# A change to a kernel

A Trainium2 kernel in raw Bass. Each change is traced through the code before it is run; then its result is given, and at the end why.

## The inputs

From the reference program:

~~~python
kernel_name = 'mk_vit_tower_cls_d1_tok_img768_r4_720362'
~~~

The reference program's inputs, by name, type and shape:

~~~text
x: float32 [16, 3, 96, 96]
cls_tok: float32 [1, 1, 192]
L0_tok_W_emb: float32 [768, 192]
L0_tok_b_emb: float32 [192]
L0_tok_pos_embedding: float32 [1, 37, 192]
L0_tok_cls_token: float32 [1, 1, 192]
L0_attn_qkv_w: float32 [576, 192]
L0_attn_out_w: float32 [192, 192]
L0_attn_anchor_q: float32 [1, 12, 192]
L0_attn_w_local: float32 []
L0_attn_w_stride: float32 []
L0_attn_w_global: float32 []
L0_ffn_Wg: float32 [192, 8]
L0_ffn_W1: float32 [8, 192, 768]
L0_ffn_b1: float32 [8, 768]
L0_ffn_W2: float32 [8, 768, 192]
L0_ffn_b2: float32 [8, 192]
~~~

## The kernel

This version passes the check below. Parts that the changes do not touch are left out, as marked.

~~~python
from contextlib import ExitStack
import numpy as np
# ... lines 3 to 9 stand in the diff
ACT = mybir.ActivationFunctionType
AX = mybir.AxisListType
IMAGES = 16
CH, SIDE, PATCH = 3, 96, 16
GRID = SIDE // PATCH
D = 192
SEQ = GRID * GRID + 2
TOK = IMAGES * SEQ
PER = 3
GTOK = PER * SEQ
GROUPS = -(-IMAGES // PER)
# ... lines 21 to 25 left out
TW = 2 * HD
# ... lines 27 to 30 left out
KCH = CH * PATCH * PATCH // 128
E, DF = 8, 768
FCH = DF // 128
TOP = 2
SLOTS = 128
REGION = -(-TOK // SLOTS)
EXTRA = (TOP * TOK - 1) // SLOTS
# ... lines 38 to 53 stand in the diff
ROWS = IMAGES * GRID
def group(g):
    n = min(PER, IMAGES - PER * g)
# ... lines 57 to 77 left out
_at = 0
# ... lines 79 to 85 stand in the diff
        p, n = CONSTS[name]
# ... lines 87 to 108 left out
    put("number", np.concatenate([np.arange(128)[:, None] + np.arange(GROUPS) * GTOK,
                                  np.arange(128)[:, None] + TOK], 1))
    put("repeat", np.arange(SEQ)[:, None] == (np.arange(GTOK) % SEQ)[None, :])
# ... lines 112 to 123 stand in the diff
                return stack.enter_context(nc.sbuf_tensor(name, shape, dt))
            return sb
        def sem(name):
            return ctx.enter_context(nc.semaphore(name))
# ... lines 128 to 134 stand in the diff
        rstd = sb("rstd", [GTOK, GROUPS])
        epsv = sb("epsv", [GTOK, 2])
        shift = sb("shift", [GTOK, GROUPS, 2])
        ones = sb("ones", [128, 256])
        lead = sb("lead", [1, 1])
        row = sb("row", [GTOK, GROUPS, TOP, ROW])
        blank = sb("blank", [SLOTS, ROW])
# ... lines 142 to 148 stand in the diff
        logit = sb("logit", [GTOK, GROUPS, E])
# ... lines 150 to 153 left out
        both = sb("both", [GTOK, GROUPS, E])
        run = sb("run", [GTOK, GROUPS + 1, E])
        pick = sb("pick", [GTOK, TOP, E])
# ... lines 157 to 168 stand in the diff
        aqT = sb("aqT", [HA, 2, HH, HD])
# ... lines 170 to 184 left out
        sb = pool(emb)
        ximg = sb("ximg", [ROWS, CH, PATCH, SIDE])
        xr = sb("xr", [ROWS, GRID, CH * PATCH, PATCH])
        qkvw = sb("qkvw", [HALF, 6, D])
# ... lines 189 to 195 stand in the diff
        qkexp = sb("qkexp", [GTOK, 2 * D])
# ... lines 197 to 210 left out
        w2_ahead.close()
# ... lines 212 to 218 stand in the diff
        full = sb("full", [1, E, REGION - 1])
        tiles = sb("tiles", [1, 4, E])
# ... lines 221 to 233 stand in the diff
        ident = const("ident")
        blk = const("blk")
# ... lines 236 to 241 left out
        before = const("before")
        ident_in = sem("ident_in")
        consts_in = sem("consts_in")
# ... lines 245 to 250 left out
        wv_in = sem("wv_in")
# ... lines 252 to 262 stand in the diff
        added = sem("added")
        xs_in = [sem(f"xs_in{i}") for i in range(NS)]
        out_done = sem("out_done")
# ... lines 266 to 284 left out
        pe_counts = sem("pe_counts")
        pe_combine_turned = sem("pe_combine_turned")
# ... lines 287 to 293 stand in the diff
        dv_eps = sem("dv_eps")
        dv_posb_zero = sem("dv_posb_zero")
        dv_class_zero = sem("dv_class_zero")
# ... lines 297 to 315 left out
        dv_combine = sem("dv_combine")
# ... lines 317 to 326 stand in the diff
        ac_anchor_exp = sem("ac_anchor_exp")
# ... lines 328 to 344 left out
        ac_heads = sem("ac_heads")
# ... lines 346 to 370 stand in the diff
        def image_rows(c, wh):
# ... lines 372 to 375 left out
        def turned(u):
            return ps[u % 4][:, 0:3 * ROWS].rearrange("p (w i b) -> p w i b", w=3, b=IMAGES)
        def xhat_bank(g):
# ... lines 379 to 385 stand in the diff
            engine.wait_ge(pe_weights_turned, 6)
# ... lines 387 to 392 stand in the diff
        def _(sp):
            for c in range(CH):
                if c == CH - 1:
                    sp.dma_start(wemb[:], w_emb.rearrange("(k p) c -> p k c", p=128)).then_inc(wemb_in, 16)
# ... lines 397 to 403 stand in the diff
            sp.dma_start(posb[1:2, :], cls0.rearrange("a b d -> (a b) d")).then_inc(pos_in, 16)
            sp.dma_start(posb[2:SEQ, :], b_emb.partition_broadcast(SEQ - 2)).then_inc(pos_in, 16)
# ... lines 406 to 408 left out
            sp.dma_start(b2s[:], b2).then_inc(wg_in, 16)
# ... lines 410 to 441 stand in the diff
                    source = sent[j * REGION]
                else:
# ... lines 444 to 473 stand in the diff
                for _ in range(count):
                    pe.matmul(bank[:, 0:128], ones[:, 0:128], ones[:, 0:128], start=True, stop=True)
# ... lines 476 to 478 left out
            def turn_patches(k):
                for wh in range(2):
# ... lines 481 to 487 left out
                    for w in range(3):
                        last = pe.transpose(ps[u % 4][:, w * ROWS:(w + 1) * ROWS],
                                            xr[:, 3 * wh + w, 8 * k:8 * k + 8, :].rearrange("p y x -> p (y x)"),
                                            ident[0:ROWS, 0:ROWS])
# ... lines 492 to 498 stand in the diff
            def first_parts(k):
                if k == 0:
                    pe.wait_ge(wemb_in, 16)
                    pe.wait_ge(dv_class_zero, 1)
# ... lines 503 to 515 left out
            pe.wait_ge(consts_in, 16)
# ... lines 517 to 551 left out
            def xhat_turn(g):
                t0, n, _ = group(g)
# ... lines 554 to 567 left out
            def project_qkv(g):
                t0, n, _ = group(g)
# ... lines 570 to 588 left out
            def project_out(g):
                t0, n, _ = group(g)
# ... lines 591 to 595 left out
            def outputs(g, i):
                t0, n, imgs = group(g)
# ... lines 598 to 611 left out
                for kind in range(2):
                    for b in range(imgs):
                        cols = slice(b * SEQ, (b + 1) * SEQ)
                        for r in range(PAIRS):
                            rows = slice(TW * r, TW * (r + 1))
# ... lines 617 to 621 left out
            def key_sums(g):
                t0, n, _ = group(g)
# ... lines 624 to 632 left out
            def turn_keys(g):
                t0, n, imgs = group(g)
# ... lines 635 to 641 left out
            def turn_queries(g):
                t0, n, imgs = group(g)
# ... lines 644 to 659 left out
            def through_anchors(g):
                t0, n, imgs = group(g)
# ... lines 662 to 687 left out
            def scores(g, i):
                t0, n, _ = group(g)
# ... lines 690 to 700 left out
                for r in range(PAIRS):
                    rows = slice(TW * r, TW * (r + 1))
# ... lines 703 to 705 left out
            def from_anchors(g):
                t0, n, _ = group(g)
# ... lines 708 to 712 left out
            def x2_turn(g):
                t0, n, _ = group(g)
# ... lines 715 to 722 left out
            def logits(g):
                t0, n, _ = group(g)
# ... lines 725 to 729 left out
            def places(g):
                t0, n, _ = group(g)
# ... lines 732 to 747 left out
            def output_biases(gs):
# ... lines 749 to 754 left out
                for g in gs:
                    t0, n, _ = group(g)
                    pe.matmul(ps[(6, 7, 4)[g // 2]][0:n, (g % 2) * 256:(g % 2) * 256 + D], cT[:, t0:t0 + n], b2s[:],
                              start=True, stop=True).then_inc(pe_out_bias, 1)
            for t in range(GROUPS + 5):
# ... lines 760 to 812 left out
                if t == 0:
                    turn_anchors()
# ... lines 815 to 820 stand in the diff
            pe.matmul(ps[0][0:1, 0:E], ones[0:GTOK, 0:1], run[:, GROUPS, :], start=True, stop=True).then_inc(pe_counts, 1)
            output_biases(range(4))
# ... lines 823 to 907 stand in the diff
            def link(ins):
                links[0] += 1
                ins.then_inc(dv, 1)
# ... lines 911 to 917 stand in the diff
            ve.memset(wT[HALF:HALF + 1, 0, 0:2 * D], 1.0).then_inc(dv_row_ones, 1)
            ve.wait_ge(dv_class_zero, 1)
            def anchor_features():
# ... lines 921 to 923 left out
                ve.scalar_tensor_tensor(anc[3][:], anc[0][:], 0.0, anc[2][:], ALU.max, ALU.add).then_inc(dv_anchors, 1)
# ... lines 925 to 932 left out
            def blend_from_largest():
                ve.wait_ge(wv_in, 48)
                link(ve.tensor_reduce(wv[:, 3:4], wv[:, 0:3], AX.X, ALU.max))
                ve.tensor_scalar(wvn[:, 0:3], wv[:, 0:3], wv[:, 3:4], None, ALU.subtract).then_inc(dv_band_diff, 1)
# ... lines 937 to 960 left out
            def features(g):
                t0, n, _ = group(g)
# ... lines 963 to 968 left out
            def scaled_queries(g):
                t0, n, _ = group(g)
# ... lines 971 to 985 left out
            def over_anchors(g):
                t0, n, imgs = group(g)
# ... lines 988 to 1005 left out
            def windows(g, i):
                t0, n, _ = group(g)
# ... lines 1008 to 1012 left out
            def residual(g):
                t0, n, _ = group(g)
# ... lines 1015 to 1137 left out
# ... lines 1138 to 1157 stand in the diff
            link(ve.tensor_reduce(count, full[:], AX.X, ALU.add))
            link(ve.tensor_tensor(ge[:, 0, 0:E, :], count.unsqueeze(1).broadcast_to([1, E, E]),
# ... lines 1160 to 1166 left out
            link(ve.tensor_reduce(tabf[:], ge[:], AX.X, ALU.add))
            link(ve.tensor_tensor(tabf[:, 1, :], tabf[:, 1, :], number[:, :, 0], ALU.add))
# ... lines 1169 to 1201 stand in the diff
            for c in range(CH):
# ... lines 1203 to 1207 left out
            ac.wait_ge(dv_class_zero, 1)
            for c in range(CH):
                ac.wait_ge(x_in[c], 16 * GRID)
                ac.activation(patch_rows(c, 1), image_rows(c, 1), ACT.Copy).then_inc(ac_patch_rows, 1)
                for k in (2 * c, 2 * c + 1):
                    ac.wait_ge(pe_patch_turned, 2 * k + 2)
                    ac.activation(patches_of(1, k), turned(2 * k + 1), ACT.Copy).then_inc(ac_patches, 1)
# ... lines 1215 to 1218 left out
            ac.activation(hbase[:], ps[5][0:GTOK, 0:D], ACT.Copy).then_inc(ac_base, 1)
            ac.wait_ge(dv_eps, 2)
            def root(g, layer):
                t0, n, _ = group(g)
# ... lines 1223 to 1234 left out
            def xhat_out(g):
                t0, n, _ = group(g)
# ... lines 1237 to 1259 left out
            def heads_out(g):
                t0, n, _ = group(g)
# ... lines 1262 to 1266 left out
            def spread(g):
                t0, n, imgs = group(g)
                ac.wait_ge(pe_queries_turned, 2 * g + 1)
                if g >= 2:
                    ac.wait_ge(pe_scores, 2 * (g - 1))
                turned_q = ps[2][0:HALF, 0:2 * GTOK].rearrange("p (i t) -> p i t", i=2)[:, :, 0:n]
                for a in range(2):
                    ins = ac.activation(qlb[:, g % 2, :, a, 0:n], turned_q, ACT.Copy, scale=parity[:, a:a + 1])
                ins.then_inc(ac_local_queries, 1)
                if g >= 2:
                    ac.wait_ge(pe_heads, g - 1)
                ac.activation(qx[:, g % 2, 0, :, 0:n], halves_of(ps[2][0:HALF, 2 * GTOK:4 * GTOK], n), ACT.Copy).then_inc(ac_strided_queries, 1)
                ac.wait_ge(pe_queries_turned, 2 * g + 2)
                if g >= 2:
                    ac.wait_ge(pe_on_anchors, g - 1)
                ac.activation(qgT[:, g % 2, :, 0:n],
                              ps[1][0:HALF, 0:2 * GTOK].rearrange("p (i t) -> p i t", i=2)[:, :, 0:n], ACT.Copy).then_inc(ac_global_queries, 1)
            def weight(g):
                t0, n, _ = group(g)
                ac.wait_ge(dv_top, g + 1)
                ac.activation(share[0:n, g, 0:1], top[0:n, g, 0:1], ACT.Exp, bias=top[0:n, g, 1:2],
                              scale=-1.0).then_inc(ac_weight_exp, 1)
            def x2_out(g):
                t0, n, _ = group(g)
# ... lines 1291 to 1293 left out
                ac.activation(x2T[:, g % 2, :, 0:n],
                              ps[1][0:HALF, 0:2 * GTOK].rearrange("p (i t) -> p i t", i=2)[:, :, 0:n],
                              ACT.Copy).then_inc(ac_x2_turned, 1)
            patches_over(ac)
            def combine_out(c):
# ... lines 1299 to 1307 stand in the diff
                    ac.wait_ge(pe_keys_turned, t)
                    if t - 1 >= 3:
                        ac.wait_ge(pe_scores, 2 * (t - 3))
                    ac.activation(kT[:, (t - 1) % 3, :, 0:n + imgs],
                                  ps[3][0:HALF, 0:2 * (GTOK + PER)].rearrange("p (i t) -> p i t", i=2)[:, :, 0:n + imgs], ACT.Copy).then_inc(ac_keys_turned, 1)
# ... lines 1313 to 1320 left out
                if t == GROUPS + 3:
# ... lines 1322 to 1331 stand in the diff
                    weight(GROUPS - 1)
                if 0 <= t - 5 < GROUPS - 2:
                    x2_out(t - 5)
                if 0 <= t - 3 < GROUPS:
                    g = t - 3
                    t0, n, imgs = group(g)
# ... lines 1338 to 1340 left out
                    ac.activation(qx[:, g % 2, 1, :, 0:n], halves_of(ps[0][0:HALF, 0:2 * GTOK], n), ACT.Copy).then_inc(ac_from_anchors, 1)
                if 0 <= t - 6 < GROUPS - 3:
                    weight(t - 6)
                if t < GROUPS:
                    t0, n, _ = group(t)
# ... lines 1346 to 1348 left out
                    ac.activation(qkexp[0:n, :], ps[2][0:n, 0:2 * D], ACT.Exp, bias=epsv[0:n, 1:2]).then_inc(ac_exp, 1)
# ... lines 1350 to 1352 left out
                    ac.activation(vtok[0:n, t % 3, :], ps[3][0:n, 0:D], ACT.Copy).then_inc(ac_v, 1)
# ... lines 1354 to 1358 left out
                if t + 3 < GROUPS:
# ... lines 1360 to 1401 stand in the diff
            for k, w in enumerate((w_loc, w_str, w_glo)):
                po.dma_start(wv[:, k:k + 1], w.partition_broadcast(GTOK)).then_inc(wv_in, 16)
            for i in range(2):
                po.dma_start(anc[0][:, i, :], anchor_q.rearrange("o a (b d) -> (o a b) d", d=HD)[i * HA:(i + 1) * HA, :]).then_inc(anc_in, 16)
            def link(ins, signal=gp):
                linked[id(signal)] = linked.get(id(signal), 0) + 1
                ins.then_inc(signal, 1)
                po.wait_ge(signal, linked[id(signal)])
            po.wait_ge(dv_anchors, 2)
            po.wait_ge(consts_in, 16)
            for i in range(2):
                link(po.tensor_tensor(aqT[:, i], anc[3][:, i, :].unsqueeze(1).broadcast_to([HA, HH, HD]),
                                      ablk.rearrange("p (a d) -> p a d", d=HD), ALU.mult), gp_anchors)
# ... lines 1415 to 1430 stand in the diff
                link(po.tensor_copy(row[0:n, g, :, D:WIDE], row[0:n, g, 0, HEAD:D].unsqueeze(1).broadcast_to([n, TOP, TAIL])))
                link(po.tensor_copy(row[0:n, g, 1, 0:D], row[0:n, g, 0, 0:D]), gp_row)
            def scatter(g):
                n = group(g)[1]
                po.wait_ge(dv_row, g + 1)
# ... lines 1436 to 1440 left out
            for g in range(GROUPS):
                t0, n, imgs = group(g)
                if g >= 4:
                    copy_row(g - 4)
                po.wait_ge(ac_v, g + 1)
                if g >= 2:
                    po.wait_ge(pe_keys_values, g - 1)
# ... lines 1448 to 1456 left out
                if g >= 2:
                    po.wait_ge(pe_heads, g - 1)
# ... lines 1459 to 1462 left out
            po.wait_ge(sent_blank, 16)
# ... lines 1464 to 1470 left out
            copy_row(5)
# ... lines 1472 to 1484 stand in the diff
def kernel(**inputs):
# ... lines 1486 to 1499 left out
~~~

## The check

Each version is built for the chip and then run in the instruction-level simulator with its race detector on. The run must end, and the outputs must be finite and agree with the reference within bounds. A version can fail by a data race, a semaphore race, a deadlock, NaN or inf, wrong values, a read of memory that it has not written, or a refusal by the build. The simulator fills memory that was never written with NaN and refuses most reads of bytes that still belong to an earlier tile. The race detector takes semaphore waits and drains, with what follows from them, as order. Queue order serves between TensorE's matmuls and transposes, except in the row-tile case below; on another engine it does not order a compute instruction's write after an earlier compute instruction's read, whatever the distance. It also counts as data races, when nothing orders them, two engines on one PSUM bank and 32-partition quadrant, reads included; two matmuls from different row tiles of one tiling mode into one bank and quadrant; and two Pool instructions in which different Q7 cores both read or both write the same 16 partitions, the cores being counted from each operand's start partition. A wait on an engine's compute instruction covers its earlier compute instructions. Most reads of SBUF or PSUM bytes last written under another tensor's name are refused, padding included.

## Change 1, to the kernel above

~~~diff
--- before.py
+++ after.py
@@ -3,7 +3,6 @@
 import concourse.bass as bass
 from concourse import mybir
 F32 = mybir.dt.float32
-F32R = mybir.dt.float32r
 I32 = mybir.dt.int32
 U32 = mybir.dt.uint32
 ALU = mybir.AluOpType
@@ -38,16 +37,16 @@
 TILES = E + EXTRA
 EMPTY = E * REGION
 PASS = DF // 2
-AHEAD = 4
+FH = FCH // 2
 WARM = 30
 HEAD = 128
 TAIL = D - HEAD
 WIDE = D + TAIL
 ROW = WIDE + 2
 DIRECT = GROUPS - 3
-REPEATS = ((0, 1, 2), (3, 4, 5), (6, 7))
-BIAS_LO = 96
-END = BIAS_LO + 1
+SPREAD = 2
+NY = 4
+BLOCKS = -(-TOK // 128)
 NS = 6
 EPS_LN = 1e-5
 EPS_DEN = 1e-6
@@ -79,7 +78,8 @@
 for _n, (_p, _c) in CONSTS.items():
     OFF[_n] = _at
     _at += _c
-CONST_COLS = _at
+LOADED = _at
+CONST_COLS = _at + TOK
 def constants():
     c = np.zeros((128, CONST_COLS), np.float32)
     def put(name, a):
@@ -112,12 +112,12 @@
     put("expert", e)
     put("full", e[:, None] * REGION * SLOTS + np.arange(1, REGION)[None, :] * SLOTS)
     put("tile", np.broadcast_to(np.arange(EXTRA)[:, None], (EXTRA, E)))
+    c[:, LOADED:] = np.arange(TOK)
     return c
 def build(nc, x, cls_tok, w_emb, b_emb, pos_emb, cls0, qkv_w, out_w, anchor_q, w_loc, w_str, w_glo,
           wg, w1, b1, w2, b2, consts, out):
     sent = nc.dram_tensor("sent", (EMPTY + 1, SLOTS, ROW), F32).ap()
     sums = nc.dram_tensor("sums", (TOK + SLOTS, D), F32).ap()
-    halves = nc.dram_tensor("halves", (2, E, DF), F32).ap()
     with ExitStack() as ctx:
         def pool(stack):
             def sb(name, shape, dt=F32):
@@ -128,7 +128,7 @@
         psum = ctx.enter_context(nc.psum_tensor("ps", [128, 8, 512], F32))
         ps = [psum[:, i, :] for i in range(8)]
         sb = pool(ctx)
-        cst = sb("cst", [128, CONST_COLS])
+        cst = sb("cst", [128, LOADED])
         h = sb("h", [GTOK, GROUPS, D])
         stats = sb("stats", [GTOK, GROUPS, 6])
         mv = sb("mv", [GTOK, GROUPS, 2])
@@ -142,7 +142,6 @@
         wgs = sb("wgs", [HALF, 2, E])
         b2s = sb("b2s", [E, D])
         x2T = sb("x2T", [HALF, 2, 2, GTOK])
-        own = sb("own", [1, E], I32)
         woT = sb("woT", [HALF, 2, D])
         oT = sb("oT", [HALF, 2, 2, GTOK])
         comb = sb("comb", [GTOK, GROUPS, E])
@@ -157,12 +156,12 @@
         index = sb("index", [GTOK, GROUPS, TOP], U32)
         share = sb("share", [GTOK, GROUPS, 2])
         part = sb("part", [GTOK, E])
-        w1s = sb("w1s", [128, E, 2, DF])
+        w1h = sb("w1h", [128, E, DF])
+        w1t = sb("w1t", [2 * TAIL, E, PASS])
         b1s = sb("b1s", [E, DF])
-        b1hi = sb("b1hi", [E, DF], F32R)
-        b1lo = sb("b1lo", [E, DF], F32R)
+        b1T = sb("b1T", [128, E, FCH])
         w2_ahead = ctx.enter_context(ExitStack())
-        pool(w2_ahead)("w2_ahead", [128, AHEAD, FCH, D])
+        pool(w2_ahead)("w2_ahead", [128, E, FCH, D])
         attn = ExitStack()
         sb = pool(attn)
         wT = sb("wT", [HALF + 1, 2, 3 * D])
@@ -189,7 +188,7 @@
         outw = sb("outw", [HALF, 2, D])
         posa = sb("posa", [SEQ, D])
         posb = sb("posb", [SEQ, D])
-        xT = sb("xT", [128, KCH, TOK])
+        xP = sb("xP", [128, KCH, TOK])
         wemb = sb("wemb", [128, KCH, D])
         emb.close()
         sb = pool(attn)
@@ -212,7 +211,6 @@
         moe = ctx.enter_context(ExitStack())
         sb = pool(moe)
         w2s = sb("w2s", [128, E, FCH, D])
-        w1hi = sb("w1hi", [128, E, 2, DF], F32R)
         cT = sb("cT", [E, TOK])
         first = sb("first", [GTOK, GROUPS, D])
         counts = sb("counts", [1, E])
@@ -221,13 +219,18 @@
         ge = sb("ge", [1, 2, EXTRA, E])
         tabf = sb("tabf", [1, 2, EXTRA])
         tab = sb("tab", [1, 2, EXTRA], I32)
+        b1x = sb("b1x", [128, EXTRA, FCH])
+        w1hx = sb("w1hx", [128, 2, DF])
+        w1tx = sb("w1tx", [2 * TAIL, 2, PASS])
+        token = sb("token", [128, TOK])
+        which = sb("which", [SLOTS, SPREAD])
+        hot = sb("hot", [SLOTS, SPREAD, TOK])
+        before_last = sb("before_last", [128, BLOCKS, D])
+        final = sb("final", [128, BLOCKS, D])
         xs = sb("xs", [SLOTS, NS, ROW])
-        xhi = sb("xhi", [128, 2, 2, SLOTS], F32R)
-        xlo = sb("xlo", [128, 2, SLOTS], F32R)
-        xend = sb("xend", [END, 2, SLOTS], F32R)
-        hid = sb("hid", [SLOTS, DF])
-        hidT = sb("hidT", [128, FCH, SLOTS])
-        ys = sb("ys", [SLOTS, 2, D])
+        xT = sb("xT", [128, 2, 2, SLOTS])
+        hidT = sb("hidT", [128, 2, FCH, SLOTS])
+        ys = sb("ys", [SLOTS, NY, D])
         def const(name):
             p, n = CONSTS[name]
             return cst[:p, OFF[name]:OFF[name] + n]
@@ -252,11 +255,9 @@
         wg_in = sem("wg_in")
         w1_in = sem("w1_in")
         b1_in = sem("b1_in")
-        bias_out = sem("bias_out")
-        bias_in = sem("bias_in")
-        dup_in = [sem(f"dup_in{i}") for i in range(len(REPEATS))]
         w2_in = sem("w2_in")
-        w2_late = sem("w2_late")
+        token_in = sem("token_in")
+        last_in = sem("last_in")
         sent_blank = sem("sent_blank")
         sent_in = sem("sent_in")
         sums_in = sem("sums_in")
@@ -287,7 +288,8 @@
         pe_out_bias = sem("pe_out_bias")
         pe_tile_turned = sem("pe_tile_turned")
         pe_hidden = sem("pe_hidden")
-        pe_hidden_turned = sem("pe_hidden_turned")
+        pe_bias_turned = sem("pe_bias_turned")
+        pe_spread = sem("pe_spread")
         pe_answers = sem("pe_answers")
         dv = sem("dv")
         dv_row_ones = sem("dv_row_ones")
@@ -317,10 +319,12 @@
         dv_count = sem("dv_count")
         dv_tab = sem("dv_tab")
         dv_first = sem("dv_first")
-        dv_w1_low = sem("dv_w1_low")
-        dv_x_low = sem("dv_x_low")
+        dv_bias_turned = sem("dv_bias_turned")
+        dv_extra = sem("dv_extra")
+        dv_hot = sem("dv_hot")
+        dv_final = sem("dv_final")
+        dv_tokens = sem("dv_tokens")
         dv_hidden = sem("dv_hidden")
-        dv_hidden_turned = sem("dv_hidden_turned")
         ac_patch_rows = sem("ac_patch_rows")
         ac_patches = sem("ac_patches")
         ac_band_exp = sem("ac_band_exp")
@@ -346,25 +350,21 @@
         ac_x2_turned = sem("ac_x2_turned")
         ac_weight_exp = sem("ac_weight_exp")
         ac_combine_turned = sem("ac_combine_turned")
-        ac_w1_high = sem("ac_w1_high")
-        ac_x_high = sem("ac_x_high")
+        ac_tokens = sem("ac_tokens")
         ac_hidden = sem("ac_hidden")
-        ac_hidden_turned = sem("ac_hidden_turned")
         ac_answers = sem("ac_answers")
         gp = sem("gp")
         gp_anchors = sem("gp_anchors")
         gp_ktok_one = sem("gp_ktok_one")
         gp_blank = sem("gp_blank")
-        gp_own = sem("gp_own")
         gp_route_zero = sem("gp_route_zero")
-        gp_bias_split = sem("gp_bias_split")
         gp_vexp_zero = sem("gp_vexp_zero")
         gp_masked_values = sem("gp_masked_values")
         gp_head_values = sem("gp_head_values")
         gp_row = sem("gp_row")
         block = ctx.enter_context(nc.Block())
         def patches_of(wh, k):
-            return xT[:, k, :].rearrange("p (b s) -> p b s", s=SEQ)[:, :, 2:SEQ].rearrange(
+            return xP[:, k, :].rearrange("p (b s) -> p b s", s=SEQ)[:, :, 2:SEQ].rearrange(
                 "p b (i w) -> p w i b", w=GRID)[:, 3 * wh:3 * wh + 3]
         def patch_rows(c, wh):
             return xr[:, 3 * wh:3 * wh + 3, c * PATCH:(c + 1) * PATCH, :]
@@ -379,7 +379,6 @@
             return ps[7] if g >= 4 else ps[g % 2]
         def halves_of(bank, n):
             return bank.rearrange("p (i t) -> p i t", i=2)[:, :, 0:n]
-        w1lo = w1s[:].bitcast(F32R)
         def patches_over(engine):
             engine.wait_ge(pe_patch_turned, 2 * KCH)
         def turning_over(engine):
@@ -387,6 +386,16 @@
             engine.wait_ge(pe_base, 1)
         def embedding_over(engine):
             engine.wait_ge(pe_embedded, GROUPS)
+        def store_block(engine, b):
+            n = min(128, TOK - 128 * b)
+            flat = out.rearrange("b s d -> (b s) d")
+            engine.wait_ge(dv_final, b + 1)
+            engine.dma_start(flat[128 * b:128 * b + n, :], final[0:n, b, :]).then_inc(out_done, 16)
+        def tokens_copied(engine, j):
+            if j == 1:
+                engine.wait_ge(ac_tokens, 1)
+            else:
+                engine.wait_ge(dv_tokens, max(j, 1))
         def attention_over(engine):
             engine.wait_ge(pe_heads, GROUPS)
         @block.sync
@@ -397,7 +406,7 @@
                 for i in range(GRID):
                     if i % 3 < 2:
                         load_rows(sp, c, i)
-            sp.dma_start(cst[:, 128:], consts[:, 128:]).then_inc(consts_in, 16)
+            sp.dma_start(cst[:, 128:], consts[:, 128:LOADED]).then_inc(consts_in, 16)
             sp.wait_ge(dv_posb_zero, 1)
             sp.dma_start(posa[0:1, :], cls_tok.rearrange("a b d -> (a b) d")).then_inc(pos_in, 16)
             sp.dma_start(posa[1:SEQ, :], pos_emb[0]).then_inc(pos_in, 16)
@@ -410,32 +419,19 @@
             sp.wait_ge(x_in[CH - 1], 16 * GRID)
             sp.wait_ge(wemb_in, 16)
             sp.dma_start(b1s[:], b1).then_inc(b1_in, 16)
-            sp.dma_start(w1s[TAIL:END, :, 1, :], b1.partition_broadcast(END - TAIL)).then_inc(b1_in, 16)
             for e in range(0, E, 2):
-                sp.dma_start(w1s[:, e:e + 2, 0], w1[e:e + 2, 0:HEAD].rearrange("e p f -> p e f")).then_inc(w1_in, 16)
-                sp.dma_start(w1s[0:TAIL, e:e + 2, 1], w1[e:e + 2, HEAD:D].rearrange("e p f -> p e f")).then_inc(w1_in, 16)
+                sp.dma_start(w1h[:, e:e + 2], w1[e:e + 2, 0:HEAD].rearrange("e p f -> p e f")).then_inc(w1_in, 16)
+                for r in range(2):
+                    sp.dma_start(w1t[TAIL * r:TAIL * (r + 1), e:e + 2],
+                                 w1[e:e + 2, HEAD:D, PASS * r:PASS * (r + 1)].rearrange("e p f -> p e f")).then_inc(w1_in, 16)
             sp.wait_ge(gp_blank, 1)
             sp.dma_start(sent.rearrange("r p c -> p r c"),
                          blank[:].unsqueeze(1).broadcast_to([SLOTS, EMPTY + 1, ROW])).then_inc(sent_blank, 16)
             sp.dma_start(sums[TOK:], blank[:, 0:D]).then_inc(sums_in, 16)
-            def load_w2(e):
-                sp.dma_start(w2s[:, e], w2[e].rearrange("(k p) c -> p k c", p=128)).then_inc(w2_in if e < AHEAD else w2_late, 16)
-            for e in range(AHEAD):
-                load_w2(e)
-            sp.wait_ge(gp_bias_split, 2)
-            sp.wait_ge(b1_in, 32)
-            sp.dma_start(halves[0], b1hi[:].bitcast(F32)).then_inc(bias_out, 16)
-            sp.dma_start(halves[1], b1lo[:].bitcast(F32)).then_inc(bias_out, 16)
-            sp.wait_ge(bias_out, 32)
-            sp.dma_start(w1s[TAIL:TAIL + 1, :, 1, :], halves[0:1]).then_inc(bias_in, 16)
-            sp.dma_start(w1s[BIAS_LO:END, :, 1, :], halves[1:2]).then_inc(bias_in, 16)
+            for e in range(E):
+                sp.dma_start(w2s[:, e], w2[e].rearrange("(k p) c -> p k c", p=128)).then_inc(w2_in, 16)
             attention_over(sp)
-            def repeat_high(e):
-                sp.wait_ge(ac_w1_high, e + 1)
-                batch = [e in b for b in REPEATS].index(True)
-                sp.dma_start(w1hi[TAIL:128, e, 1, :].bitcast(F32), w1hi[0:TAIL, e, 1, :].bitcast(F32)).then_inc(dup_in[batch], 16)
-            for e in REPEATS[0]:
-                repeat_high(e)
+            sp.dma_start(token[:], consts[:, LOADED:]).then_inc(token_in, 16)
             sp.wait_ge(sent_in, 16 * TOP * GROUPS)
             def load_tile(j):
                 if j < E:
@@ -444,30 +440,24 @@
                     place_of = sp.value_load(tab[0:1, 1, j - E:j - E + 1], min_val=0, max_val=EMPTY)
                     source = sent[bass.ds(place_of, 1)].rearrange("r p c -> (r p) c")
                 sp.dma_start(xs[:, j % NS, :], source).then_inc(xs_in[j % NS], 16)
-            for j in range(3):
+            for j in range(NS):
                 load_tile(j)
-            for e in REPEATS[1]:
-                repeat_high(e)
-            for j in range(3, NS):
-                load_tile(j)
-            for e in range(AHEAD, E):
-                load_w2(e)
             for g in range(GROUPS):
                 t0, n, _ = group(g)
                 sp.wait_ge(dv_first, g + 1)
                 sp.dma_start(sums[t0:t0 + n, :], first[0:n, g, :]).then_inc(sums_in, 16)
-            for e in REPEATS[2]:
-                repeat_high(e)
             sp.wait_ge(dv_tab, 1)
             for j in range(NS, TILES):
                 sp.wait_ge(pe_tile_turned, j - NS + 1)
                 sp.wait_ge(added, 16 * (j - NS + 1))
                 load_tile(j)
-            sp.wait_ge(added, 16 * TILES)
-            flat = out.rearrange("b s d -> (b s) d")
-            sp.dma_start(flat.rearrange("(q r) c -> q (r c)", q=IMAGES),
-                         sums[0:TOK].rearrange("(q r) c -> q (r c)", q=IMAGES)).then_inc(out_done, 16)
-            sp.wait_ge(out_done, 16)
+            sp.wait_ge(added, 16 * (TILES - SPREAD))
+            sp.dma_start(before_last[:, 0:BLOCKS - 1],
+                         sums[0:128 * (BLOCKS - 1)].rearrange("(b p) c -> p b c", p=128)).then_inc(last_in, 16)
+            sp.dma_start(before_last[0:TOK - 128 * (BLOCKS - 1), BLOCKS - 1], sums[128 * (BLOCKS - 1):TOK]).then_inc(last_in, 16)
+            for b in range(0, BLOCKS, 2):
+                store_block(sp, b)
+            sp.wait_ge(out_done, 16 * BLOCKS)
         @block.tensor
         def _(pe):
             def hold_clock(bank, count):
@@ -492,7 +482,7 @@
                     last.then_inc(pe_patch_turned, 1)
             def embed_part(g, k):
                 t0, n, _ = group(g)
-                ins = pe.matmul(ps[6 + g % 2][0:n, 0:D], xT[:, k, t0:t0 + n], wemb[:, k, :],
+                ins = pe.matmul(ps[6 + g % 2][0:n, 0:D], xP[:, k, t0:t0 + n], wemb[:, k, :],
                                 start=(k == 0), stop=(k == KCH - 1))
                 if k == KCH - 1:
                     ins.then_inc(pe_embedded, 1)
@@ -815,6 +805,12 @@
                     xhat_turn(1)
                     embed(2)
                     embed(3)
+            def turn_biases():
+                pe.wait_ge(b1_in, 16)
+                pe.wait_ge(ac_combine_turned, 2)
+                for k in range(FCH):
+                    last = pe.transpose(ps[5][:, k * E:(k + 1) * E], b1s[:, k * 128:(k + 1) * 128], ident[0:E, 0:E])
+                last.then_inc(pe_bias_turned, 1)
             hold_clock(ps[3], 2)
             places(GROUPS - 1)
             pe.wait_ge(dv_both, 2 * GROUPS)
@@ -823,85 +819,75 @@
             turn_combine(range(4, GROUPS))
             hold_clock(ps[3], 3)
             output_biases(range(4, GROUPS))
+            turn_biases()
             hold_clock(ps[3], 2)
             def turn_tokens(j):
                 pe.wait_ge(xs_in[j % NS], 16 * (j // NS + 1))
                 if j >= 2:
-                    pe.wait_ge(dv_x_low, j - 1)
+                    tokens_copied(pe, j - 2)
                 pe.transpose(ps[j % 2][:, 0:SLOTS], xs[:, j % NS, 0:HEAD], ident)
                 pe.transpose(ps[j % 2][:, SLOTS:2 * SLOTS],
                              xs[:, j % NS, HEAD:WIDE],
                              ident).then_inc(pe_tile_turned, 1)
-            def of_expert(weights, expert):
-                return weights[:, bass.ds(expert, 1)].rearrange("p e f -> p (e f)")
-            def hidden(j, expert):
-                pe.wait_ge(ac_x_high, j + 1)
-                pe.wait_ge(dv_x_low, j + 1)
-                for c in range(2):
-                    if j >= 1:
-                        pe.wait_ge(dv_hidden if c else ac_hidden, j)
-                    cols = slice(c * PASS, (c + 1) * PASS)
-                    products = ((xhi[:, j % 2, 0, :], w1hi[:, :, 0, cols]),
-                                (xlo[:, j % 2, :], w1hi[:, :, 0, cols]),
-                                (xhi[:, j % 2, 0, :], w1lo[:, :, 0, cols]),
-                                (xhi[:, j % 2, 1, :], w1hi[:, :, 1, cols]),
-                                (xend[:, j % 2, :], w1lo[0:END, :, 1, cols]))
-                    for n, (xx, ww) in enumerate(products):
-                        last = pe.matmul(ps[2 + c][:, 0:PASS], xx, of_expert(ww, expert),
-                                         start=(n == 0), stop=(n == len(products) - 1))
-                    last.then_inc(pe_hidden, 1)
-            def turn_hidden(j):
+            def hidden(j):
+                tokens_copied(pe, j)
                 if j >= 1:
-                    pe.wait_ge(ac_hidden_turned, j)
-                    pe.wait_ge(dv_hidden_turned, j)
-                for c in range(2):
-                    pe.wait_ge(dv_hidden if c else ac_hidden, j + 1)
-                    for k in range(3):
-                        last = pe.transpose(ps[4 + c][:, k * 128:(k + 1) * 128],
-                                            hid[:, (3 * c + k) * 128:(3 * c + k + 1) * 128], ident)
-                    last.then_inc(pe_hidden_turned, 1)
-            def answers(j, expert):
+                    pe.wait_ge(ac_hidden, j)
+                    pe.wait_ge(dv_hidden, j)
+                if j >= E:
+                    pe.wait_ge(dv_extra, j - E + 1)
+                for q in range(FH):
+                    for r in range(2):
+                        k = FH * r + q
+                        heads = w1h[:, j, :] if j < E else w1hx[:, j % 2, :]
+                        pe.matmul(ps[2 + r][:, q * SLOTS:(q + 1) * SLOTS], heads[:, k * 128:(k + 1) * 128], xT[:, j % 2, 0, :], start=True, stop=False)
+                    for r in range(2):
+                        rows = slice(TAIL * r, TAIL * (r + 1))
+                        ends = w1t[rows, j, :] if j < E else w1tx[rows, j % 2, :]
+                        last = pe.matmul(ps[2 + r][:, q * SLOTS:(q + 1) * SLOTS], ends[:, q * 128:(q + 1) * 128],
+                                         xT[rows, j % 2, 1, :], start=False, stop=True)
+                last.then_inc(pe_hidden, 1)
+            def answers(j):
                 if j >= 2:
                     pe.wait_ge(ac_answers, j - 1)
-                pe.wait_ge(ac_hidden_turned, j + 1)
-                pe.wait_ge(dv_hidden_turned, j + 1)
+                pe.wait_ge(ac_hidden, j + 1)
+                pe.wait_ge(dv_hidden, j + 1)
+                if j == E:
+                    pe.wait_ge(dv_tab, 1)
+                if j >= E:
+                    expert = pe.value_load(tab[0:1, 0, j - E:j - E + 1], min_val=0, max_val=E - 1)
                 for k in range(FCH):
-                    last = pe.matmul(ps[6 + j % 2][:, 0:D], hidT[:, k, :],
-                                     of_expert(w2s[:, :, k, :], expert),
-                                     start=(k == 0), stop=(k == FCH - 1))
+                    if j < E:
+                        ww = w2s[:, j, k, :]
+                    else:
+                        ww = w2s[:, bass.ds(expert, 1), k, :].rearrange("p e f -> p (e f)")
+                    last = pe.matmul(ps[6 + j % 2][:, 0:D], hidT[:, j % 2, k, :], ww, start=(k == 0), stop=(k == FCH - 1))
                 last.then_inc(pe_answers, 1)
-            pe.wait_ge(dv_count, 1)
+            def spread(j):
+                s = j - (TILES - SPREAD)
+                pe.wait_ge(ac_answers, j + 1)
+                pe.wait_ge(dv_hot, s + 1)
+                for b in range(BLOCKS):
+                    n = min(128, TOK - 128 * b)
+                    ins = pe.matmul(ps[(4, 5, 1)[b // 2]][0:n, (b % 2) * 256:(b % 2) * 256 + D], hot[:, s, 128 * b:128 * b + n],
+                                    ys[:, j % NY, :], start=(s == 0 and b % 2 == 0), stop=(s == SPREAD - 1), skip_group_check=True)
+                    if s == SPREAD - 1:
+                        ins.then_inc(pe_spread, 1)
             turn_tokens(0)
             turn_tokens(1)
-            pe.wait_ge(gp_own, 1)
-            pe.wait_ge(bias_in, 32)
-            experts = {}
-            for j in range(TILES + 1):
-                if j < E:
-                    pe.wait_ge(ac_w1_high, j + 1)
-                    pe.wait_ge(dv_w1_low, j + 1)
-                    for batch, repeated in enumerate(REPEATS):
-                        if j == repeated[0]:
-                            pe.wait_ge(dup_in[batch], 16 * len(repeated))
-                    experts[j] = pe.value_load(own[0:1, j:j + 1], min_val=0, max_val=E - 1)
-                elif j < TILES:
-                    if j == E:
-                        pe.wait_ge(dv_tab, 1)
-                    experts[j] = pe.value_load(tab[0:1, 0, j - E:j - E + 1], min_val=0, max_val=E - 1)
-                if j < TILES:
-                    hidden(j, experts[j])
+            pe.wait_ge(w1_in, 16 * 3 * (E // 2))
+            for j in range(TILES):
+                hidden(j)
                 if j == 1:
-                    pe.wait_ge(w2_in, 16 * AHEAD)
-                if j == AHEAD + 1:
-                    pe.wait_ge(w2_late, 16 * (E - AHEAD))
+                    pe.wait_ge(w2_in, 16 * E)
+                    pe.wait_ge(dv_first, GROUPS - 2)
                 if j >= 1:
-                    answers(j - 1, experts[j - 1])
+                    answers(j - 1)
                 if j + 2 < TILES:
                     turn_tokens(j + 2)
-                if j == 0:
-                    pe.wait_ge(dv_first, GROUPS)
-                if j < TILES:
-                    turn_hidden(j)
+            answers(TILES - 1)
+            for j in range(TILES - SPREAD, TILES):
+                spread(j)
         @block.vector
         def _(ve):
             links = [0]
@@ -911,7 +897,7 @@
                 ve.wait_ge(dv, links[0])
             ve.memset(ones[:], 1.0).then_inc(dv_one, 1)
             ve.memset(posb[0:1, :], 0.0).then_inc(dv_posb_zero, 1)
-            ve.memset(xT[:].rearrange("p k (b s) -> p k b s", s=SEQ)[:, :, :, 0:2], 0.0).then_inc(dv_class_zero, 1)
+            ve.memset(xP[:].rearrange("p k (b s) -> p k b s", s=SEQ)[:, :, :, 0:2], 0.0).then_inc(dv_class_zero, 1)
             ve.memset(epsv[:, 0:1], EPS_LN).then_inc(dv_eps, 1)
             ve.memset(epsv[:, 1:2], -1.0).then_inc(dv_eps, 1)
             ve.memset(xhT[HALF:HALF + 1, 0, :], 1.0).then_inc(dv_row_ones, 1)
@@ -1138,20 +1124,9 @@
             send_direct(GROUPS - 1)
             combine(GROUPS - 1)
             attention_over(ve)
-            link(ve.tensor_scalar(xend[TAIL:BIAS_LO], ones[TAIL:BIAS_LO, 0:2].unsqueeze(2).broadcast_to([BIAS_LO - TAIL, 2, SLOTS]),
-                                  0.0, None, ALU.mult))
-            for r in (TAIL, BIAS_LO):
-                link(ve.tensor_copy(xend[r:r + 1], ones[r:r + 1, 0:2].unsqueeze(2).broadcast_to([1, 2, SLOTS])))
-            def weights_low(e):
-                ve.wait_ge(ac_w1_high, e + 1)
-                ve.tensor_tensor(w1lo[:, e, 0], w1s[:, e, 0], w1hi[:, e, 0].bitcast(F32), ALU.subtract)
-                ve.tensor_tensor(w1lo[0:TAIL, e, 1], w1s[0:TAIL, e, 1], w1hi[0:TAIL, e, 1].bitcast(F32),
-                                 ALU.subtract).then_inc(dv_w1_low, 1)
             ve.wait_ge(pe_counts, 1)
             ve.tensor_copy(counts[:], ps[0][0:1, 0:E]).then_inc(dv_count, 1)
             ve.wait_ge(dv_count, 1)
-            weights_low(0)
-            weights_low(1)
             count, start, end, rest = (tiles[:, k, :] for k in range(4))
             link(ve.tensor_tensor(full[:], counts[:].unsqueeze(2).broadcast_to([1, E, REGION - 1]),
                                   const("full").rearrange("p (e r) -> p e r", e=E), ALU.is_gt))
@@ -1169,33 +1144,50 @@
             link(ve.tensor_scalar(tabf[:, 0, :], tabf[:, 0, :], float(E - 1), None, ALU.min))
             link(ve.tensor_scalar(tabf[:, 1, :], tabf[:, 1, :], 1.0, float(EMPTY), ALU.add, ALU.min))
             ve.tensor_copy(tab[:], tabf[:]).then_inc(dv_tab, 1)
-            def tokens_low(j):
-                ve.wait_ge(ac_x_high, j + 1)
+            ve.wait_ge(pe_bias_turned, 1)
+            ve.tensor_copy(b1T[:].rearrange("p e k -> p k e"), ps[5][:, 0:FCH * E].rearrange("p (k e) -> p k e", e=E)).then_inc(dv_bias_turned, 1)
+            def tokens(j):
+                ve.wait_ge(pe_tile_turned, j + 1)
                 if j >= 2:
-                    ve.wait_ge(pe_hidden, 2 * (j - 1))
-                ve.tensor_tensor(xlo[:, j % 2, :], ps[j % 2][:, 0:SLOTS], xhi[:, j % 2, 0].bitcast(F32), ALU.subtract)
-                ve.tensor_tensor(xhi[TAIL:128, j % 2, 1, :], ps[j % 2][TAIL:128, SLOTS:2 * SLOTS],
-                                 xhi[TAIL:128, j % 2, 1].bitcast(F32), ALU.subtract).then_inc(dv_x_low, 1)
-            tokens_low(0)
-            tokens_low(1)
+                    ve.wait_ge(pe_hidden, j - 1)
+                ve.tensor_copy(xT[:, j % 2].rearrange("p i t -> p (i t)"), ps[j % 2][:, 0:2 * SLOTS]).then_inc(dv_tokens, 1)
+            def extra(j):
+                expert = ve.value_load(tab[0:1, 0, j - E:j - E + 1], min_val=0, max_val=E - 1)
+                ve.tensor_copy(b1x[:, j - E, :], b1T[:, bass.ds(expert, 1), :].rearrange("p e k -> p (e k)"))
+                ve.tensor_copy(w1hx[:, j % 2, :], w1h[:, bass.ds(expert, 1), :].rearrange("p e f -> p (e f)"))
+                ve.tensor_copy(w1tx[:, j % 2, :], w1t[:, bass.ds(expert, 1), :].rearrange("p e f -> p (e f)")).then_inc(dv_extra, 1)
+            def one_hot(j):
+                s = j - (TILES - SPREAD)
+                ve.wait_ge(pe_tile_turned, j + 1)
+                link(ve.tensor_copy(which[:, s:s + 1], xs[:, j % NS, WIDE + 1:].bitcast(U32)))
+                ve.tensor_scalar(hot[:, s, :], token[:], which[:, s:s + 1], None, ALU.is_equal).then_inc(dv_hot, 1)
+            tokens(0)
             for g in range(GROUPS):
                 t0, n, _ = group(g)
                 ve.wait_ge(pe_out_bias, 2 * (g // 2) + 2)
                 ve.tensor_tensor(first[0:n, g, :], ps[(6, 7, 4)[g // 2]][0:n, (g % 2) * 256:(g % 2) * 256 + D],
                                  h[0:n, g, :], ALU.add).then_inc(dv_first, 1)
             for j in range(TILES):
-                ve.wait_ge(pe_hidden, 2 * j + 2)
-                if j >= 1:
-                    ve.wait_ge(pe_hidden_turned, 2 * j)
-                ve.tensor_scalar(hid[:, PASS:DF], ps[3][:, 0:PASS], 0.0, None, ALU.max).then_inc(dv_hidden, 1)
+                ve.wait_ge(pe_hidden, j + 1)
+                if j >= 2:
+                    ve.wait_ge(pe_answers, j - 1)
+                for q in range(FH):
+                    k = FH + q
+                    bias = b1T[:, j, k:k + 1] if j < E else b1x[:, j - E, k:k + 1]
+                    last = ve.tensor_scalar(hidT[:, j % 2, k, :], ps[3][:, q * SLOTS:(q + 1) * SLOTS], bias, 0.0, ALU.add, ALU.max)
+                last.then_inc(dv_hidden, 1)
                 if j + 2 < TILES:
-                    tokens_low(j + 2)
-                ve.wait_ge(pe_hidden_turned, 2 * j + 2)
-                if j >= 1:
-                    ve.wait_ge(pe_answers, j)
-                ve.tensor_copy(hidT[:, 3:6, :].rearrange("p k t -> p (k t)"), ps[5][:, 0:PASS]).then_inc(dv_hidden_turned, 1)
-                if j + 2 < E:
-                    weights_low(j + 2)
+                    tokens(j + 2)
+                if E <= j + 2 < TILES:
+                    extra(j + 2)
+                if TILES - SPREAD <= j + 1 < TILES:
+                    one_hot(j + 1)
+            ve.wait_ge(last_in, 32)
+            for b in range(BLOCKS):
+                n = min(128, TOK - 128 * b)
+                ve.wait_ge(pe_spread, b + 1)
+                ve.tensor_tensor(final[0:n, b, :], ps[(4, 5, 1)[b // 2]][0:n, (b % 2) * 256:(b % 2) * 256 + D],
+                                 before_last[0:n, b, :], ALU.add).then_inc(dv_final, 1)
         @block.scalar
         def _(ac):
             ac.dma_start(cst[:, 0:128], consts[:, 0:128]).then_inc(ident_in, 16)
@@ -1299,9 +1291,6 @@
                 lo, hi = 4 * c * GTOK, (4 * GTOK, TOK)[c]
                 ac.wait_ge(pe_combine_turned, c + 1)
                 ac.activation(cT[:, lo:hi], ps[5][0:E, 0:hi - lo], ACT.Copy).then_inc(ac_combine_turned, 1)
-            def weights_high(e):
-                ac.activation(w1hi[:, e, 0], w1s[:, e, 0], ACT.Copy)
-                ac.activation(w1hi[0:TAIL, e, 1], w1s[0:TAIL, e, 1], ACT.Copy).then_inc(ac_w1_high, 1)
             for t in range(GROUPS + 5):
                 if 0 <= t - 1 < GROUPS:
                     t0, n, imgs = group(t - 1)
@@ -1322,10 +1311,7 @@
                     weight(GROUPS - 3)
                     x2_out(GROUPS - 2)
                 if t == GROUPS + 3:
-                    attention_over(ac)
-                    ac.wait_ge(w1_in, 16 * E)
                     root(GROUPS - 1, 1)
-                    weights_high(0)
                     weight(GROUPS - 2)
                     combine_out(0)
                     x2_out(GROUPS - 1)
@@ -1360,42 +1346,32 @@
                     root(t + 3, 0)
                 if 0 <= t - 4 < GROUPS - 1:
                     root(t - 4, 1)
-                if t >= GROUPS + 3:
-                    weights_high(t - GROUPS - 2)
-            weights_high(3)
-            weights_high(4)
-            def tokens_high(j):
-                ac.wait_ge(pe_tile_turned, j + 1)
-                if j >= 2:
-                    ac.wait_ge(pe_hidden, 2 * (j - 1))
-                ac.activation(xhi[:, j % 2], ps[j % 2][:, 0:2 * SLOTS].rearrange("p (i t) -> p i t", i=2), ACT.Copy)
-                ac.activation(xend[0:TAIL, j % 2, :], ps[j % 2][0:TAIL, SLOTS:2 * SLOTS], ACT.Copy).then_inc(ac_x_high, 1)
+            attention_over(ac)
             def weigh(j):
                 ac.wait_ge(pe_answers, j + 1)
+                if j >= NY:
+                    ac.wait_ge(added, 16 * (j - NY + 1))
+                ac.activation(ys[:, j % NY, :], ps[6 + j % 2][:, 0:D], ACT.Copy,
+                              scale=xs[:, j % NS, WIDE:WIDE + 1]).then_inc(ac_answers, 1)
+            combine_out(1)
+            ac.wait_ge(pe_tile_turned, 2)
+            ac.activation(xT[:, 1].rearrange("p i t -> p (i t)"), ps[1][:, 0:2 * SLOTS], ACT.Copy).then_inc(ac_tokens, 1)
+            ac.wait_ge(dv_bias_turned, 1)
+            for j in range(TILES):
+                if j >= E:
+                    ac.wait_ge(dv_extra, j - E + 1)
+                ac.wait_ge(pe_hidden, j + 1)
                 if j >= 2:
-                    ac.wait_ge(added, 16 * (j - 1))
-                ac.activation(ys[:, j % 2, :], ps[6 + j % 2][:, 0:D], ACT.Copy,
-                              scale=xs[:, j % NS, WIDE:WIDE + 1]).then_inc(ac_answers, 1)
-            weights_high(5)
-            combine_out(1)
-            tokens_high(0)
-            tokens_high(1)
-            for j in range(TILES):
-                ac.wait_ge(pe_hidden, 2 * j + 1)
-                if j >= 1:
-                    ac.wait_ge(pe_hidden_turned, 2 * j - 1)
-                ac.activation(hid[:, 0:PASS], ps[2][:, 0:PASS], ACT.Relu).then_inc(ac_hidden, 1)
+                    ac.wait_ge(pe_answers, j - 1)
+                for k in range(FH):
+                    bias = b1T[:, j, k:k + 1] if j < E else b1x[:, j - E, k:k + 1]
+                    last = ac.activation(hidT[:, j % 2, k, :], ps[2][:, k * SLOTS:(k + 1) * SLOTS], ACT.Relu, bias=bias)
+                last.then_inc(ac_hidden, 1)
                 if j >= 1:
                     weigh(j - 1)
-                if j + 2 < TILES:
-                    tokens_high(j + 2)
-                if j + 6 < E:
-                    weights_high(j + 6)
-                ac.wait_ge(pe_hidden_turned, 2 * j + 1)
-                if j >= 1:
-                    ac.wait_ge(pe_answers, j)
-                ac.activation(hidT[:, 0:3, :].rearrange("p k t -> p (k t)"), ps[4][:, 0:PASS], ACT.Copy).then_inc(ac_hidden_turned, 1)
             weigh(TILES - 1)
+            for b in range(1, BLOCKS, 2):
+                store_block(ac, b)
         @block.gpsimd
         def _(po):
             linked = {}
@@ -1415,16 +1391,12 @@
             link(po.memset(qktok[96:GTOK + 1], 1.0), gp_ktok_one)
             link(po.memset(blank[:, 0:WIDE + 1], 0.0))
             link(po.tensor_copy(blank[:, WIDE + 1:ROW].bitcast(U32), const("number")[:, GROUPS:GROUPS + 1]), gp_blank)
-            link(po.tensor_copy(own[:], const("expert")), gp_own)
             for g in range(GROUPS):
                 link(po.tensor_copy(row[:, g, :, WIDE + 1].bitcast(U32),
                                     const("number")[0:GTOK, g:g + 1].broadcast_to([GTOK, TOP])))
             link(po.memset(both[:], 0.0), gp_route_zero)
             link(po.memset(run[:, 0, :], 0.0), gp_route_zero)
             link(po.tensor_copy(run[0:1, 0, :], const("region")), gp_route_zero)
-            po.wait_ge(b1_in, 32)
-            link(po.tensor_copy(b1hi[:], b1s[:]), gp_bias_split)
-            link(po.tensor_tensor(b1lo[:], b1s[:], b1hi[:].bitcast(F32), ALU.subtract), gp_bias_split)
             def copy_row(g):
                 n = group(g)[1]
                 po.wait_ge(ac_x2, g + 1)
@@ -1472,13 +1444,13 @@
             scatter(4)
             scatter(5)
             po.wait_ge(sums_in, 16 * (GROUPS + 1))
-            for j in range(TILES):
+            for j in range(TILES - SPREAD):
                 po.wait_ge(ac_answers, j + 1)
                 if j >= 1:
                     po.wait_ge(added, 16 * j)
                 po.indirect_dma_start(sums, bass.IndirectOffsetOnAxis(ap=xs[:, j % NS, WIDE + 1:].bitcast(U32), axis=0),
-                                      ys[:, j % 2, :], None, compute_op=ALU.add).then_inc(added, 16)
-            po.wait_ge(added, 16 * TILES)
+                                      ys[:, j % NY, :], None, compute_op=ALU.add).then_inc(added, 16)
+            po.wait_ge(added, 16 * (TILES - SPREAD))
 _INS = ["x", "cls_tok", "L0_tok_W_emb", "L0_tok_b_emb", "L0_tok_pos_embedding", "L0_tok_cls_token",
         "L0_attn_qkv_w", "L0_attn_out_w", "L0_attn_anchor_q", "L0_attn_w_local", "L0_attn_w_stride",
         "L0_attn_w_global", "L0_ffn_Wg", "L0_ffn_W1", "L0_ffn_b1", "L0_ffn_W2", "L0_ffn_b2"]
~~~

### Trace

1. The diff in order.
- Constants: `AHEAD`, `REPEATS`, `BIAS_LO` and `F32R` go. `FH`=3, `SPREAD`=2, `NY`=4, `BLOCKS` arrive, and `consts` gains TOK token-number columns after `LOADED`.
- Buffers: `w1s`, `w1hi`, the split biases, `own` and `halves` go. `w1h`, `w1t`, `b1T` come, `w2_ahead` covers all E experts, and `xT` of the embedding becomes `xP`.
- MoE pool: new `b1x`, `w1hx`, `w1tx`, `token`, `which`, `hot`, `before_last`, `final`, `xT`, a two-slot `hidT` and a four-slot `ys`.
- Semaphores: new `token_in`, `last_in`, `pe_bias_turned`, `pe_spread`, `dv_bias_turned`, `dv_extra`, `dv_hot`, `dv_final`, `dv_tokens`, `ac_tokens`.
- Sync: new weight loads, `token` load, `before_last` load, stores of even blocks.
- Tensor: `turn_biases` (bank 5), `hidden` (2, 3), `answers` (6, 7), `spread` (4, 5, 1).
- Vector: `b1T`, `tokens`, `extra`, `one_hot`, `hidT` halves, `final`.
- Scalar: the `hidT` first half, `weigh`, odd stores. Pool: stops accumulating at TILES - SPREAD.

2. Numbers. TOK=16*38=608, GTOK=114, GROUPS=6, REGION=5, EXTRA=1215//128=9, TILES=17. BLOCKS=5, the last of 96 rows. The spread tiles are 15 and 16.

3. Space. While attention lives, `w1s` (49152 B) becomes 24576+12288 B, `b1hi`/`b1lo` (6144 B) become 192 B, and `w2_ahead` grows from 18432 to 36864 B. With `own` gone, the net is about +160 B. The full total cannot be formed from the printed lines. The MoE pool loses 49152 B of `w1hi` and gains far less. `w2s` is exactly `w2_ahead`'s 36864 B, so loading all eight experts before `attention_over(sp)` stays inside the reserved bytes.

4. Does the weight load count match? Four pairs, three DMAs each, 16 apiece: 192. `pe.wait_ge(w1_in, 16 * 3 * (E // 2))` is 192. `w2_in` reaches 128, matching `16 * E`.

5. Does `hidden` compute the right product? For r, q the head columns are (3r+q)*128, and `w1t` rows 64r hold columns 384r onward, so `q*128` agrees. `xs[:, j % NS, HEAD:WIDE]` is the 64 tail columns twice, by `copy_row`, so both partition halves of `xT[:, :, 1]` hold the tail. The 64-row matmuls write bank 2 for r=0 and bank 3 for r=1, so the two row tiles never share a bank. Each q group ends before the next `start=True` in its bank, so the Trainium skill's PSUM page, where a starting matmul clears the bits of its whole bank, harms nothing here.

6. Token turns. Vector copies tiles 0, 2, 3, ..., giving `dv_tokens` 1, 2, 3; Scalar copies tile 1. `tokens_copied(pe, 2)` needs 2 and tile 2 is the second copy. For tile 16 it needs 16: copies are 1+15=16. `turn_tokens(3)` waits `ac_tokens`. The bank reuse is ordered, and no cycle appears: tile 0's copy waits for `pe_tile_turned` 1, issued after the bias turn.

7. Does Vector read its own `tab` unguarded in `extra`? At j=6 it has passed `ve.wait_ge(pe_hidden, 7)`, and PE's `hidden(0)` waited on `dv_tokens` 1, incremented after the `tab` write. That chain orders it, and covers `b1T` likewise. `extra(j+2)` overwrites `w1hx[:, j % 2]` only after `hidden(j)` is counted.

8. Ring reuse. `hidT` waits `pe_answers` j-1, so `answers(j-2)` is done. `ys` slot 0 for tile 16 waits `added` 16*13, covering tile 12. Scalar's `b1T` reads follow `ac.wait_ge(dv_bias_turned, 1)`. `answers(0)` waits `dv_first` 4, which frees banks 6 and 7.

9. `one_hot(15)`: `ve.tensor_scalar(hot[:, s, :], token[:], which[:, s:s + 1], ...)`. Who orders `token`? It is filled by `sp.dma_start(token[:], consts[:, LOADED:]).then_inc(token_in, 16)`. `token_in` is a new name, and the printed added lines contain only its creation and this increment. No engine waits on it. Could the wait for `xs_in`, on later DMAs from the same queue, stand in? The Trainium skill's DMA page says completion is not FIFO per issuing engine and that only a DMA's own full increment shows its data has landed. Nothing orders Vector's read after this write: a data race on SBUF. In time the load is issued long before tile 15, so its bytes have probably landed, but order is lacking.

10. Does `spread` accumulate correctly? Block 0 with s=0 starts bank 4; block 1 has `start=False` on cleared bits and overwrites; s=1 adds. Empty slots carry numbers from 608 up, matching no token, with zero scale. Bank 4's earlier reader, `first` for groups 4 and 5, precedes `dv_hot`, and so does the `tokens(15)` read of bank 1.

11. The readout. PE increments `pe_spread` per block when s=1, while blocks 0 and 1 share bank 4 at columns 0 and 256. Vector does `ve.wait_ge(pe_spread, b + 1)`: for b=0 it waits for 1, then reads bank 4, partitions 0-127. PE's next instruction is block 1 into bank 4, same quadrants. Does `last_in` order this? It follows `added` for tiles 0 to 14, with no dependence on `pe_spread` 2. So PE's block 1 write and Vector's block 0 read are unordered. The PSUM page counts disjoint columns of one bank and quadrant as a collision. Blocks 2 and 3 in bank 5 repeat it.

12. Remaining stores: `out_done` gets 16 from each of five blocks, three on Sync and two on Scalar, meeting `16 * BLOCKS`. Each store waits `dv_final` b+1.

13. Weighing. Two unordered pairs stand: `token` read without `token_in`, and bank 4 read while block 1 may be written. The first is met at `one_hot(15)`, before the spread. Both are missing orders in the program, on any schedule a detector built on waits examines. No hang or build fault was found ahead of them, and values would probably be right. A data race is expected.

Verdict before the run: it fails with a data race (chance of passing: 4 in 100).

### Result

The version failed with a data race.

~~~text
PsumBankConflict: PSUM bank conflict (core 0): PE WRITE(ps) and the earlier DVE READ(ps) both use PSUM bank 0, partitions 0-31, and nothing orders them: the earlier instruction is DVE instruction #219 and engine PE is only synchronized with DVE instructions through #218.
Prior Instruction I-2692 : DVE TensorCopy wait:S[pe_counts]>=1 out=[dt.float32@counts_set:[[8, 1], [1, 8]]] in=[dt.float32@ps_set:[[4096, 1], [1, 8]]]  update:S[dv_count]++1
Current Instruction I-1310 :  PE Matmult wait:S[xs_in0]>=16 out=[dt.float32@ps_set:[[4096, 128], [1, 128]]] in=[dt.float32@cst_set:[[1015, 128], [1, 128]], dt.float32@xs_set:[[1548, 128], [1, 128]]] start_tensor_calc=True stop_tensor_calc=True is_transpose=True tile_size=(128, 128) tile_position=(0, 0) 
~~~

## Trying a fix

The message sets PE's transpose I-1310, waiting on `xs_in0`, against DVE's earlier `tensor_copy(counts[:], ps[0][0:1, 0:E])` I-2692, which increments `dv_count`; PE knows DVE only through #218, one instruction short of #219. The change deleted `pe.wait_ge(dv_count, 1)` ahead of `turn_tokens(0)`. Tile 0 can therefore overwrite bank 0 before the counts are read, since neither `turn_biases` nor `xs_in` waits on that copy. The repair restores the wait there, before the first new write of bank 0. Two further missing orders stand, as steps 9 and 11 found: `one_hot` never waits on `token_in`, and Vector reads bank 4 or 5 after only its first block. They need a `token_in` wait and a count covering both blocks of a bank.

~~~diff
--- before.py
+++ after.py
@@ -874,4 +874,5 @@
                     if s == SPREAD - 1:
                         ins.then_inc(pe_spread, 1)
+            pe.wait_ge(dv_count, 1)
             turn_tokens(0)
             turn_tokens(1)
@@ -1160,4 +1161,5 @@
                 s = j - (TILES - SPREAD)
                 ve.wait_ge(pe_tile_turned, j + 1)
+                ve.wait_ge(token_in, 16)
                 link(ve.tensor_copy(which[:, s:s + 1], xs[:, j % NS, WIDE + 1:].bitcast(U32)))
                 ve.tensor_scalar(hot[:, s, :], token[:], which[:, s:s + 1], None, ALU.is_equal).then_inc(dv_hot, 1)
@@ -1186,5 +1188,5 @@
             for b in range(BLOCKS):
                 n = min(128, TOK - 128 * b)
-                ve.wait_ge(pe_spread, b + 1)
+                ve.wait_ge(pe_spread, min(b | 1, BLOCKS - 1) + 1)
                 ve.tensor_tensor(final[0:n, b, :], ps[(4, 5, 1)[b // 2]][0:n, (b % 2) * 256:(b % 2) * 256 + D],
                                  before_last[0:n, b, :], ALU.add).then_inc(dv_final, 1)
~~~

`dv_count` rises after a copy that needs only `pe_counts`, which PE raises earlier, so the restored wait closes no cycle. `token_in` reaches 16 from a load that waits on `pe_heads` alone. The `pe_spread` thresholds become 2, 2, 4, 4, 5, within its five increments, so each bank is read after its last write. No space is added. The remaining risk is an order hidden in left-out attention lines, now that the later pool's layout has moved. Chance of passing: 82 in 100.

The patched version passed the check.

The check now passes, so the restored `dv_count` wait cures the reported fault. The `token_in` and `pe_spread` hunks were tested by no run alone, and the patched version was not run on a chip. The forecast's "waits on `pe_heads` alone" is false: earlier Sync waits, such as `gp_blank`, also stand before that load. So is its "needs only `pe_counts`": the copy also stands behind Vector's earlier waits, such as `attention_over(ve)`. That `token_in` is a missing order is doubtful, as the hindsight shows. Given up are token turns that start before the counts are copied and the overlap of a bank's first readout with its second block; the change otherwise stays.

## Why change 1 failed

Before the change, the deleted wait stood ahead of `turn_tokens(0)` and held back its transposes until the counts had been copied. The rule agrees with the Trainium skill's PSUM page: two engines on one bank and quadrant at the same time raise an error and spoil reads. The copied columns 0 to 7 are also overwritten, so a chip could be harmed whenever the transpose writes before the copy has finished reading, whether or not the two overlap.

The trace in hindsight. The right outcome was reached by other causes than the reported one: no step listed the wait removed before `turn_tokens(0)`. Step 6's "The bank reuse is ordered" is false for the first reuse of bank 0, because `tokens_copied` guards the turns only from j=2. Step 13's "The first is met at `one_hot(15)`" is false: the run stops earlier. Its "Two unordered pairs stand" leaves out the pair on bank 0.

Step 9's "Nothing orders Vector's read after this write" is doubtful, and so is its claim that only a DMA's own full increment shows its data has landed. By the DMA page, each engine's semaphore increment lands after that engine's earlier writes. The `token` load and the later tile loads each cover 128 partitions, so likely use all 16 engines; `xs_in` then covers `token`, and the added wait is likely more order than needed.

Step 11's shared banks were not reached in the failing run. By the code that fault is real, and the patched version orders it.

To carry over. When a rewrite removes a semaphore wait, list every access that the wait ordered and find what now orders each later conflicting access after it, including in the first loop trips that skip the loop's own waits. In PSUM, any access by another engine to the same bank and quadrant conflicts, a read after a read included.
